# A change to a kernel

A Trainium2 kernel in Tile for eight cores. Each change is traced through the code before it is run; then its result is given, and at the end why.

## The inputs

From the reference program:

~~~python
kernel_name = 'mk_recurrent_d2_jaxref_r8_a46f0c'
~~~

The reference program's inputs, by name, type and shape, before any split over the cores:

~~~text
L0_attn_hidden_states: bfloat16 [8, 512, 256]
L0_attn_Wq: bfloat16 [256, 2048]
L0_attn_Wk: bfloat16 [256, 1024]
L0_attn_Wv: bfloat16 [256, 1024]
L0_attn_Wg: bfloat16 [256, 8]
L0_attn_Wc: bfloat16 [2048, 256]
L0_attn_bc: bfloat16 [256]
L0_ffn_Wr: bfloat16 [32, 256]
L0_ffn_br: bfloat16 [32]
L0_ffn_W1: bfloat16 [32, 128, 256]
L0_ffn_W2: bfloat16 [32, 256, 128]
L0_ffn_Ws1: bfloat16 [256, 256]
L0_ffn_Ws2: bfloat16 [256, 256]
L1_attn_Wu: bfloat16 [256, 256]
L1_attn_bu: bfloat16 [256]
L1_attn_Wv: bfloat16 [256, 256]
L1_attn_bv: bfloat16 [256]
L1_attn_Wg1: bfloat16 [64, 256]
L1_attn_bg1: bfloat16 [64]
L1_attn_Wg2: bfloat16 [256, 64]
L1_attn_bg2: bfloat16 [256]
L1_attn_conv_w: bfloat16 [256, 1, 3]
L1_attn_conv_b: bfloat16 [256]
L1_ffn_w_router: bfloat16 [256, 16]
L1_ffn_we1: bfloat16 [16, 256, 128]
L1_ffn_we3: bfloat16 [16, 256, 128]
L1_ffn_we2: bfloat16 [16, 128, 256]
L1_ffn_ws1: bfloat16 [256, 512]
L1_ffn_ws3: bfloat16 [256, 512]
L1_ffn_ws2: bfloat16 [512, 256]
~~~

## The kernel

This version passes the check below.

~~~python
import contextlib
from concourse import mybir
import concourse.bass as bass
from concourse.masks import make_identity
BF = mybir.dt.bfloat16
F32 = mybir.dt.float32
AF = mybir.ActivationFunctionType
ALU = mybir.AluOpType
AX = mybir.AxisListType
PSUM = bass.MemoryType.PSUM
DRAM = bass.MemoryType.DRAM
def input_shard_spec():
    return {"L0_attn_hidden_states": (("core_a", "core_b", "hbm"), None, None)}
def kernel(tc, ins, outs):
    nc = tc.nc
    V, S, G, T = nc.vector, nc.scalar, nc.gpsimd, nc.tensor
    out = outs[0]
    def evac(eng, dst, src):
        if eng == "V":
            V.tensor_copy(dst, src)
        else:
            S.activation(dst, src, AF.Copy)
    pools = contextlib.ExitStack()
    with (
        tc.tile_pool(name="w", bufs=1) as w,
        tc.tile_pool(name="wk", bufs=2) as wk,
        tc.tile_pool(name="dr", bufs=1, space=DRAM) as dr,
        tc.tile_pool(name="psC", bufs=2, space=PSUM) as psC,
        tc.tile_pool(name="psD", bufs=1, space=PSUM) as psD,
        pools,
    ):
        pj = contextlib.ExitStack()
        psP = pj.enter_context(tc.tile_pool(name="psP", bufs=4, space=PSUM))
        def A(name="A"):
            return psA.tile([128, 1024], F32, tag="A", name=name)
        def C(name="C"):
            return psC.tile([128, 512], F32, tag="C", name=name)
        def D(i, name="D", bf=False):
            return psD.tile([128, 1024] if bf else [128, 512], BF if bf else F32, tag="D%d" % i, name=name)
        def Cb(name="Cb"):
            return psC.tile([128, 1024], BF, tag="C", name=name)
        def W(shape, dt, name, tag=None):
            return w.tile(shape, dt, name=name, tag=tag or name)
        def load(name, shape, ap, tag=None):
            t = W(shape, BF, name, tag)
            nc.sync.dma_start(out=t[:], in_=ap)
            return t
        def load_T(name, src, rows, cols):
            t = W([128, cols // 128, rows], BF, name)
            nc.sync.dma_start_transpose(out=t[:], in_=src[:, :])
            return t
        x_in = ins["L0_attn_hidden_states"]
        xb = load("xb", [128, 4, 256], x_in.rearrange("o (a p) c -> p (o a) c", p=128))
        wg = load("wg", [128, 2, 8], ins["L0_attn_Wg"].rearrange("(k p) n -> p k n", p=128))
        wrT = load_T("wrT", ins["L0_ffn_Wr"], 32, 256)
        br = W([128, 32], BF, "br")
        nc.vector.memset(br[:], 0.0)
        nc.sync.dma_start(out=br[0:1, :], in_=ins["L0_ffn_br"].rearrange("(o n) -> o n", o=1))
        wkv = W([128, 2, 2, 1024], BF, "wkv", "t_kv")
        wkk, wv = wkv[:, 0], wkv[:, 1]
        nc.sync.dma_start(out=wkk, in_=ins["L0_attn_Wk"].rearrange("(k p) n -> p k n", p=128))
        wq = load("wq", [128, 2, 2048], ins["L0_attn_Wq"].rearrange("(k p) n -> p k n", p=128), "t_q")
        nc.sync.dma_start(out=wv, in_=ins["L0_attn_Wv"].rearrange("(k p) n -> p k n", p=128))
        Ld = {}
        Ld["wuT"] = load_T("wuT", ins["L1_attn_Wu"], 256, 256)
        Ld["wvT"] = load_T("wvT", ins["L1_attn_Wv"], 256, 256)
        Ld["wg1T"] = W([128, 2, 128], BF, "wg1T")
        nc.vector.memset(Ld["wg1T"][:, :, 64:128], 0.0)
        nc.sync.dma_start_transpose(out=Ld["wg1T"][:, :, 0:64], in_=ins["L1_attn_Wg1"][:, :])
        wg2 = load("wg2", [128, 2, 64], ins["L1_attn_Wg2"].rearrange("(k p) n -> p k n", p=128))
        cwt = load("cwt", [128, 2, 3], ins["L1_attn_conv_w"].rearrange("(k p) o n -> p k (o n)", p=128))
        b4 = W([128, 5, 2], BF, "b4")
        with nc.allow_non_contiguous_dma(reason="small bias loads"):
            for i, n in enumerate(("L1_attn_bu", "L1_attn_bv", "L1_attn_bg2")):
                nc.sync.dma_start(out=b4[:, i, :], in_=ins[n].rearrange("(k p) -> p k", p=128))
            nc.sync.dma_start(out=b4[:, 4, :], in_=ins["L1_attn_conv_b"].rearrange("(k p) -> p k", p=128))
            nc.sync.dma_start(out=b4[0:64, 3, 0:1], in_=ins["L1_attn_bg1"].rearrange("(p o) -> p o", o=1))
        Ld["wr1"] = load("wr1", [128, 2, 16], ins["L1_ffn_w_router"].rearrange("(k p) n -> p k n", p=128))
        w1T = W([128, 2, 32, 128], BF, "w1T")
        nc.sync.dma_start_transpose(out=w1T[:].rearrange("p k e m -> p k (e m)"),
                                    in_=ins["L0_ffn_W1"].rearrange("e m d -> (e m) d"))
        w2T = W([128, 32, 256], BF, "w2T")
        nc.sync.dma_start_transpose(out=w2T[:].rearrange("p e d -> p (e d)").unsqueeze(1),
                                    in_=ins["L0_ffn_W2"].rearrange("e d m -> (e d) m"))
        ident = W([128, 128], BF, "ident")
        make_identity(nc, ident[:])
        ones1 = W([128, 128], BF, "ones1")
        V.memset(ones1[:], 1.0)
        mhalf = W([128, 4], F32, "mhalf")
        V.memset(mhalf[:], -0.5)
        v = W([128, 4, 8, 129], BF, "v", "t_v")
        V.memset(v[:, :, :, 128:129], 1.0)
        offt = W([8, 1], F32, "offt")
        OFF = 6.906768
        V.memset(offt[:], OFF)
        identf = W([8, 8], F32, "identf")
        make_identity(nc, identf[:])
        lg3 = W([128, 512], BF, "lg3")
        G.memset(lg3[:], 0.0)
        sel = W([128, 8, 128], BF, "sel", "go")
        G.memset(sel[:], 0.0)
        for q in range(2):
            G.affine_select(sel[:], sel[:], pattern=[[-1, 8], [0, 128]], compare_op=ALU.not_equal, fill=1.0,
                            base=-32 * q, channel_multiplier=1)
        zr = W([128, 256], F32, "zr")
        V.memset(zr[:], 0.0)
        warm = W([128, 512], BF, "warm", "t_GA")
        V.memset(warm[:], 0.0)
        class LN:
            def __init__(self, src, a0, dst, nm):
                self.src, self.a0, self.dst = src, a0, dst
                self.st = W([128, 2, 6], F32, nm + "st")
                self.mv = W([128, 2, 2], F32, nm + "mv")
                self.rs = W([128, 2], F32, nm + "rs")
            def stats(self, i):
                V.bn_stats(self.st[:, i, :], self.src[:, self.a0 + i, :])
            def aggr(self):
                for i in range(2):
                    V.bn_aggr(self.mv[:, i, :], self.st[:, i, :])
                V.tensor_scalar(self.rs[:], self.mv[:, :, 1], 1e-5, None, op0=ALU.add)
            def rstd(self):
                G.tensor_tensor(self.rs[:], self.rs[:], mhalf[:, 0:2], op=ALU.pow)
            def norm(self):
                for i in range(2):
                    V.tensor_scalar(self.dst[:, self.a0 + i, :], self.src[:, self.a0 + i, :],
                                    self.mv[:, i, 0:1], self.rs[:, i:i + 1], op0=ALU.subtract, op1=ALU.mult)
        def tr_half(src, a0, p):
            for k in range(2):
                for i in range(2):
                    T.transpose(p[:, k * 256 + i * 128:k * 256 + (i + 1) * 128],
                                src[:, a0 + i, k * 128:(k + 1) * 128], ident[:])
        def tr_evac(eng, dst, off, p):
            evac(eng, dst[:, :, off:off + 256], p[:, 0:512].rearrange("p (k t) -> p k t", k=2))
        def flat(t):
            return t.rearrange("p a b -> p (a b)")
        manual = contextlib.ExitStack()
        manual.enter_context(tc.manual_schedule(engines={
            mybir.EngineType.PE, mybir.EngineType.Activation, mybir.EngineType.DVE, mybir.EngineType.Pool}))
        wp = D(0, "warmp")
        for i in range(13):
            T.matmul(wp[:], warm[:, 0:128], warm[:], start=True, stop=True)
        xn = W([128, 4, 256], BF, "xn", "t_xn")
        xT = W([128, 2, 512], BF, "xT0")
        lns = [LN(xb, 2 * hf, xn, "n0%d" % hf) for hf in range(2)]
        for f in ("stats0", "stats1", "aggr", "rstd", "norm"):
            for ln in lns:
                if f[:-1] == "stats":
                    ln.stats(int(f[-1]))
                else:
                    getattr(ln, f)()
        for hf in range(2):
            p = Cb("xTp")
            tr_half(xn, 2 * hf, p)
            tr_evac("VA"[hf], xT, hf * 256, p)
        ga = W([8, 512], F32, "ga", "sa1")[:]
        gm = W([8, 512], F32, "gm", "x1")[:]
        lg = W([8, 512], F32, "lg")
        ng = W([128, 4, 8], F32, "ng")
        GA = W([128, 8, 384], BF, "GA", "t_GA")
        blkA = ((0, 0, 256, 0), (1, 128, 256, 256))
        blkB = ((0, 256, 512, 0), (1, 256, 512, 256), (2, 256, 512, 512), (3, 384, 512, 768))
        gp = C("gp")
        for k in range(2):
            T.matmul(gp[0:8, :], wg[:, k, :], xT[:, k, :], start=k == 0, stop=k == 1)
        S.activation(ga, gp[0:8, :], AF.Abs, bias=offt[:])
        V.tensor_scalar(gm, gp[0:8, :], OFF, 0.0, op0=ALU.add, op1=ALU.min)
        S.activation(ga, ga, AF.Exp, scale=-1.0)
        S.activation(ga, ga, AF.Ln, bias=1.0)
        def fg_scan():
            V.tensor_tensor_scan(lg[:], gm, ga, 0.0, op0=ALU.add, op1=ALU.subtract)
            V.tensor_copy(lg3[0:8, :], lg[:])
            V.tensor_tensor(lg3[32:40, :], lg[:], lg3[0:8, :], op=ALU.subtract)
        ngp = [None]
        def fg_tr():
            ngp[0] = C("ngp")
            for j in range(4):
                T.transpose(ngp[0][:, j * 8:(j + 1) * 8], lg[:, j * 128:(j + 1) * 128], identf[:])
        def fg_ng():
            V.tensor_scalar(ng[:].rearrange("p a b -> p (a b)"), ngp[0][:, 0:32], -1.0, None, op0=ALU.mult)
        def gates(hf, h, ring):
            Gt, blk = (GA, blkA) if hf == 0 else (Ld["GB"], blkB)
            p = D(ring, "lgp")
            T.matmul(p[:, 0:256], sel[:, h, :], lg3[:, hf * 256:(hf + 1) * 256], start=True, stop=True)
            for (j, t0, t1, o) in blk:
                S.activation(Gt[:, h, o:o + t1 - t0], p[:, t0 - hf * 256:t1 - hf * 256], AF.Exp,
                             bias=ng[:, j, h:h + 1])
                if t0 <= j * 128:
                    m = (j + 1) * 128 - t0
                    d = Gt[:, h, o:o + m]
                    G.affine_select(d, d, pattern=[[1, m]], compare_op=ALU.is_ge, fill=0.0,
                                    base=t0 - j * 128, channel_multiplier=-1)
        xnl = W([128, 4, 256], BF, "xnl", "t_xl")
        xn32 = W([128, 4, 256], F32, "xn32", "t_GB")
        xTl = W([128, 2, 512], BF, "xTl", "t_xTl")
        nb = W([128, 4], F32, "nb")
        def rt_lo(hf):
            mv, rs = lns[hf].mv, lns[hf].rs
            n = nb[:, 2 * hf:2 * hf + 2]
            V.scalar_tensor_tensor(n, mv[:, :, 0], -1.0, rs[:], op0=ALU.mult, op1=ALU.mult)
            for i in range(2):
                a = 2 * hf + i
                G.tensor_scalar(xn32[:, a, :], xb[:, a, :], rs[:, i:i + 1], nb[:, a:a + 1],
                                op0=ALU.mult, op1=ALU.add)
                G.tensor_tensor(xnl[:, a, :], xn32[:, a, :], xn[:, a, :], op=ALU.subtract)
        def rt_tr(hf):
            p = Cb("xTlp")
            tr_half(xnl, 2 * hf, p)
            tr_evac("A", xTl, hf * 256, p)
        sg = W([128, 4, 8, 4], F32, "sg")
        sgf = sg[:].rearrange("p a g e -> p (a g e)")
        def rt_mm():
            rp = C("rp")
            for a in range(4):
                o = rp[:, a * 32:(a + 1) * 32]
                for k in range(2):
                    T.matmul(o, xT[:, k, a * 128:(a + 1) * 128], wrT[:, k, :], start=k == 0, stop=False)
                    T.matmul(o, xTl[:, k, a * 128:(a + 1) * 128], wrT[:, k, :], start=False, stop=False)
                T.matmul(o, ones1[:], br[:], start=False, stop=True)
            S.activation(sgf, rp[:, 0:128], AF.Exp, scale=-1.0)
        t4 = W([128, 32, 6], F32, "t4")
        gw = W([128, 4, 8], F32, "gw")
        m8 = W([128, 4, 8], F32, "m8")
        gk = W([128, 4, 8], F32, "gk")
        ms = W([128, 4, 32], F32, "ms")
        m8b = W([128, 4, 8], F32, "m8b")
        ek = W([128, 4, 32], F32, "ek")
        rsum = W([128, 4], F32, "rsum")
        gate = W([128, 4, 32], BF, "gate")
        gT = W([32, 512], BF, "gT")
        gTd = dr.tile([32, 512], BF, name="gTd")
        def rt_1():
            V.tensor_scalar(sgf, sgf, 1.0, None, op0=ALU.add)
            V.reciprocal(sgf, sgf)
        sg3 = sg[:].rearrange("p a g e -> p (a g) e")
        def rt_2():
            V.tensor_tensor(t4[:, :, 0:3], sg3[:, :, 0:3], sg3[:, :, 1:4], op=ALU.add)
            V.tensor_tensor(t4[:, :, 3:5], sg3[:, :, 0:2], sg3[:, :, 2:4], op=ALU.add)
            V.tensor_tensor(t4[:, :, 5:6], sg3[:, :, 0:1], sg3[:, :, 3:4], op=ALU.add)
            V.reduce_max(gw[:].rearrange("p a g -> p (a g)"), t4[:], axis=AX.X)
        def rt_3():
            for a in range(4):
                V.max(m8[:, a, :], gw[:, a, :])
            V.tensor_tensor(gk[:], gw[:], m8[:, :, 3:4].to_broadcast([128, 4, 8]), op=ALU.is_ge)
            V.tensor_tensor(ms[:].rearrange("p a (g e) -> p (a g) e", e=4), sg3,
                            gk[:].rearrange("p a g -> p (a g)").unsqueeze(2).to_broadcast([128, 32, 4]), op=ALU.mult)
        def rt_4():
            for a in range(4):
                V.max(m8b[:, a, :], ms[:, a, :])
            V.tensor_tensor(ek[:], ms[:], m8b[:, :, 5:6].to_broadcast([128, 4, 32]), op=ALU.is_ge)
            V.tensor_tensor(ms[:], ms[:], ek[:], op=ALU.mult)
        def rt_5():
            V.reduce_sum(rsum[:], ms[:], axis=AX.X)
            V.tensor_scalar(rsum[:], rsum[:], 1e-20, None, op0=ALU.add)
            V.reciprocal(rsum[:], rsum[:])
            V.scalar_tensor_tensor(gate[:], ms[:], 2.5, rsum[:].unsqueeze(2).to_broadcast([128, 4, 32]),
                                   op0=ALU.mult, op1=ALU.mult)
        def load_gates(src, e, hf, parts=1):
            t = wk.tile([128, 16, 256], BF, name="gb")
            d = 16 // parts
            for i in range(0, 16, d):
                nc.sync.dma_start(
                    out=t[:, i:i + d, :],
                    in_=src[e + i:e + i + d, hf * 256:(hf + 1) * 256].unsqueeze(0).to_broadcast([128, d, 256]))
            return t
        gbs = {}
        def rt_6():
            gtp = Cb("gtp")
            for a in range(4):
                T.transpose(gtp[0:32, a * 128:(a + 1) * 128], gate[:, a, :], ident[:])
            V.tensor_copy(gT[:], gtp[0:32, 0:512])
            nc.sync.dma_start(out=gTd[:], in_=gT[:])
            gbs[0, 0] = load_gates(gTd, 0, 0, 4)
            gbs[0, 1] = load_gates(gTd, 16, 0)
        bias = W([128, 5, 2], F32, "bias")
        hb = W([128, 2], F32, "hb")
        cwf = W([128, 2, 3], F32, "cwf")
        wg2T = W([128, 2, 128], BF, "wg2T")
        def l1_const():
            V.tensor_copy(bias[:, 0:3, :], b4[:, 0:3, :])
            V.tensor_copy(bias[:, 4, :], b4[:, 4, :])
            V.tensor_copy(bias[0:64, 3, 0:1], b4[0:64, 3, 0:1])
            V.tensor_scalar(hb[:], bias[:, 2, :], 0.5, None, op0=ALU.mult)
            V.tensor_copy(cwf[:], cwt[:])
            wtp = Cb("wtp")
            for k in range(2):
                T.transpose(wtp[0:64, k * 128:(k + 1) * 128], wg2[:, k, :], ident[:])
            V.memset(bias[64:128, 3, 0:1], 0.0)
            V.memset(wg2T[64:128, :, :], 0.0)
            V.tensor_copy(wg2T[0:64, :, :].rearrange("p a b -> p (a b)"), wtp[0:64, 0:256])
        kT = W([128, 8, 512], BF, "kT", "t_kT")
        qT = W([128, 16, 512], BF, "qT", "sh1")
        def proj(eng, dst, wt, hp):
            for i in range(2):
                p = psP.tile([128, 512], F32, tag="P", name="pj")
                for k in range(2):
                    T.matmul(p[:], wt[:, k, (2 * hp + i) * 128:(2 * hp + i + 1) * 128],
                             xT[:, k, :], start=k == 0, stop=k == 1)
                evac(eng[i], dst[:, 2 * hp + i, :], p[:])
        def proj_v(eng, a):
            for i in range(2):
                p = psP.tile([128, 512], F32, tag="P", name="vp")
                for k in range(2):
                    T.matmul(p[:], xT[:, k, a * 128:(a + 1) * 128],
                             wv[:, k, i * 512:(i + 1) * 512], start=k == 0, stop=k == 1)
                evac(eng[i], v[:, a, 4 * i:4 * i + 4, 0:128], p[:].rearrange("p (h d) -> p h d", d=128))
        def gA(h):
            return lambda: gates(0, h, 1)
        rt_lo(0)
        rt_lo(1)
        tiles = [(proj, kT, wkk, i) for i in range(4)] + [(proj, qT, wq, i) for i in range(8)] + \
            [(proj_v, a) for a in range(4)]
        engs = ["VV", "VV", "AA", "AA"] + ["VA", "VA", "VA", "AA", "VA", "AA", "VA", "AA"] + ["VA"] * 4
        steps = {1: [fg_scan], 3: [fg_tr, fg_ng], 4: [lambda: rt_tr(0)], 5: [lambda: rt_tr(1)], 6: [rt_mm], 7: [rt_1],
                 8: [rt_2, gA(0)], 9: [rt_3], 10: [rt_4], 11: [rt_5, gA(1)], 13: [rt_6], 15: [l1_const]}
        for n, (t, e) in enumerate(zip(tiles, engs)):
            t[0](e, *t[1:])
            for f in steps.get(n, ()):
                f()
        manual.close()
        pj.close()
        psA = pools.enter_context(tc.tile_pool(name="psA", bufs=2, space=PSUM))
        Ld["GB"] = W([128, 8, 896], BF, "GB", "t_GB")
        SC = 1.0 / (128.0 ** 0.5)
        yTs = {}
        def attn_S(hf, h, r):
            p = A("S")
            if hf == 0:
                a = wk.tile([128, 2, 384], BF, name="at0", tag="at", bufs=4)
                for r in range(2):
                    for (j, t0, t1, o) in blkA:
                        T.matmul(p[:, r * 512 + o:r * 512 + o + t1 - t0], kT[:, h, j * 128:(j + 1) * 128],
                                 qT[:, 2 * h + r, t0:t1], start=True, stop=True)
                S.activation(a[:], p[:].rearrange("p (r n) -> p r n", r=2)[:, :, 0:384], AF.Square, scale=SC)
                V.tensor_tensor(a[:], a[:], GA[:, h, :].unsqueeze(1).to_broadcast([128, 2, 384]), op=ALU.mult)
                return [a[:, 0, :], a[:, 1, :]]
            a = wk.tile([128, 896], BF, name="at1", tag="at", bufs=4)
            for (j, t0, t1, o) in blkB:
                T.matmul(p[:, o:o + t1 - t0], kT[:, h, j * 128:(j + 1) * 128],
                         qT[:, 2 * h + r, t0:t1], start=True, stop=True)
            S.activation(a[:], p[:, 0:896], AF.Square, scale=SC)
            V.tensor_tensor(a[:], a[:], Ld["GB"][:, h, :], op=ALU.mult)
            return [a[:]]
        def attn_V(hf, h, a):
            if h == 0:
                yTs[hf] = wk.tile([128, 8, 4, 128], BF, name="yT", bufs=1)
            yT = yTs[hf]
            blk = blkA if hf == 0 else blkB
            yb = wk.tile([128, 2, 2, 128], BF, name="yb", bufs=4)
            rn = wk.tile([128, 2, 2], F32, name="rn")
            for i in range(2):
                it = 2 * hf + i
                p = C("y")
                for r in range(2):
                    for (j, t0, t1, o) in blk:
                        if j > it:
                            continue
                        c = o + it * 128 - t0
                        T.matmul(p[:, r * 129:(r + 1) * 129], a[r][:, c:c + 128], v[:, j, h, :],
                                 start=j == 0, stop=j == it)
                pv = p[:, 0:258].rearrange("p (c d) -> p c d", d=129)
                V.tensor_scalar(rn[:, i, :], pv[:, :, 128], 1e-6, None, op0=ALU.add)
                V.reciprocal(rn[:, i, :], rn[:, i, :])
                V.tensor_tensor(yb[:, i, :, :], pv[:, :, 0:128],
                                rn[:, i, :].unsqueeze(2).to_broadcast([128, 2, 128]), op=ALU.mult)
            nc.sync.dma_start_transpose(out=yT[:, h, :, :], in_=yb[:].rearrange("p i r d -> p (i r d)"))
        def moe0_up(hf, g):
            n = 4 if g < 8 else 2
            p = A("h")
            for i in range(n):
                for k in range(2):
                    l = w1T[:, k, 4 * g + i, :] if g < 8 else Ld["ws1T"][:, k, i * 128:(i + 1) * 128]
                    T.matmul(p[:, i * 256:(i + 1) * 256], l, xT[:, k, hf * 256:(hf + 1) * 256],
                             start=k == 0, stop=k == 1)
            q = wk.tile([128, 1024], BF, name="q", bufs=4)
            r = wk.tile([128, 1024], BF, name="r", bufs=3)
            if hf == 0 and g % 2:
                V.tensor_scalar(r[:, 0:n * 256], p[:, 0:n * 256], 0.0, None, op0=ALU.max)
            else:
                S.activation(r[:, 0:n * 256], p[:, 0:n * 256], AF.Relu)
            V.tensor_tensor(q[:, 0:n * 256], r[:, 0:n * 256], r[:, 0:n * 256], op=ALU.mult)
            if g < 8:
                o = 4 * (g % 4)
                G.tensor_tensor(q[:], q[:], gbs[hf, g // 4][:, o:o + 4, :].rearrange("p a b -> p (a b)"), op=ALU.mult)
            return q
        accs = {}
        def moe0_down(hf, g, q):
            if g == 0:
                accs[hf] = D(hf, "acc")
            acc = accs[hf]
            n = 4 if g < 8 else 2
            for i in range(n):
                for a in range(2):
                    T.matmul(acc[:, a * 256:(a + 1) * 256], q[:, i * 256 + a * 128:i * 256 + (a + 1) * 128],
                             w2T[:, 4 * g + i, :] if g < 8 else Ld["ws2T"][:, i, :],
                             start=g == 0 and i == 0 and a == 0, stop=g == 8 and i == n - 1,
                             skip_group_check=True)
        x1 = W([128, 4, 256], F32, "x1")
        zT = W([128, 2, 514], BF, "zT", "t_xTl")
        xn1 = W([128, 4, 256], BF, "xn1", "t_xl")
        cTd = dr.tile([16, 512], BF, name="cTd")
        cT = W([16, 512], BF, "cT")
        cwp = W([128, 2, 128], BF, "cwp")
        go = W([128, 2, 512], BF, "go")
        kc0 = W([128, 2, 256], F32, "kc0")
        cbs = {}
        def chain(hf):
            sl = wk.tile([128, 2, 256], F32, name="sl", bufs=1)
            ln = LN(x1, 2 * hf, xn1, "n1%d" % hf)
            xh = x1[:, 2 * hf:2 * hf + 2, :]
            if hf == 0:
                S.activation(flat(sl[:]), accs[hf][:], AF.Silu)
                yield
                p = D(hf, "wcp")
            else:
                p = C("wcp")
            def wc_mm(c):
                for h in range(16):
                    T.matmul(p[:, c * 256:(c + 1) * 256], yTs[hf][:, h // 2, 2 * c + h % 2, :], Ld["wc"][:, h, :],
                             start=h == 0, stop=h == 15)
            def resid(c):
                V.tensor_tensor(sl[:, c, :], p[:, c * 256:(c + 1) * 256], sl[:, c, :], op=ALU.mult)
                V.tensor_tensor(x1[:, 2 * hf + c, :], sl[:, c, :], x1[:, 2 * hf + c, :], op=ALU.add)
                ln.stats(c)
            wc_mm(0)
            yield
            if hf == 1:
                S.activation(flat(sl[:]), accs[hf][:], AF.Silu)
            wc_mm(1)
            G.tensor_tensor(xh, sl[:], Ld["bc"][:].unsqueeze(1).to_broadcast([128, 2, 256]), op=ALU.mult)
            G.tensor_tensor(xh, xh, xb[:, 2 * hf:2 * hf + 2, :], op=ALU.add)
            yield
            resid(0)
            if hf == 0:
                yield
            if hf == 0:
                V.memset(zT[:, :, 0:1], 0.0)
                V.memset(cwp[:], 0.0)
                V.memset(zT[:, :, 513:514], 0.0)
            resid(1)
            ln.aggr()
            yield
            ln.rstd()
            yield
            if hf == 0:
                yield
                yield
            ln.norm()
            yield
            p = D(hf, "xTp1", True)
            tr_half(xn1, 2 * hf, p)
            if hf == 0:
                yield
            tr_evac("A", zT, 1 + hf * 256, p)
            yield
            rp = D(hf, "rp1")
            for a in range(2):
                t0 = 1 + (2 * hf + a) * 128
                for k in range(2):
                    T.matmul(rp[:, a * 16:(a + 1) * 16], zT[:, k, t0:t0 + 128], Ld["wr1"][:, k, :],
                             start=k == 0, stop=k == 1)
            yield
            def w2(nm, n=16):
                return wk.tile([128, 2, n], F32, name=nm, bufs=1)
            n8, dd, mk, th = w2("n8", 8), w2("dd"), w2("mk"), w2("th")
            lo = rp[:, 0:32].rearrange("p (a e) -> p a e", a=2)
            for a in range(2):
                V.max(n8[:, a, :], lo[:, a, :])
            V.tensor_tensor(dd[:], lo, n8[:, :, 0:1].to_broadcast([128, 2, 16]), op=ALU.subtract)
            V.tensor_tensor(mk[:], lo, n8[:, :, 3:4].to_broadcast([128, 2, 16]), op=ALU.is_ge)
            yield
            S.activation(th[:], dd[:], AF.Tanh, scale=0.5)
            yield
            V.tensor_scalar(dd[:], th[:], -1.0, 1.0, op0=ALU.mult, op1=ALU.add)
            V.reciprocal(dd[:], dd[:])
            V.scalar_tensor_tensor(dd[:], th[:], 1.0, dd[:], op0=ALU.add, op1=ALU.mult)
            V.tensor_tensor(dd[:], dd[:], mk[:], op=ALU.mult)
            rs1 = wk.tile([128, 2], F32, name="rs1", bufs=1)
            V.reduce_sum(rs1[:], dd[:], axis=AX.X)
            V.reciprocal(rs1[:], rs1[:])
            cw = cwp[:, :, 0:16]
            V.scalar_tensor_tensor(cw, dd[:], 0.8, rs1[:].unsqueeze(2).to_broadcast([128, 2, 16]),
                                   op0=ALU.mult, op1=ALU.mult)
            yield
            ctp = D(hf, "ctp", True)
            for a in range(2):
                T.transpose(ctp[:, a * 128:(a + 1) * 128], cwp[:, a, :], ident[:])
            yield
            h = slice(hf * 256, (hf + 1) * 256)
            V.tensor_copy(cT[:, h], ctp[0:16, 0:256])
            nc.sync.dma_start(out=cTd[:, h], in_=cT[:, h])
            cbs[hf] = load_gates(cTd, 0, hf)
            yield
        def l1_attn(hf):
            def R(nm):
                return D(0, nm) if hf == 0 else C(nm)
            z = zT[:, :, 1 + hf * 256:1 + (hf + 1) * 256]
            p = R("hg")
            for k in range(2):
                T.matmul(p[:, 0:256], Ld["wg1T"][:, k, :], z[:, k, :], start=k == 0, stop=k == 1)
            yield
            hg = wk.tile([128, 256], BF, name="hg", bufs=1)
            S.activation(hg[:], p[:, 0:256], AF.Relu, bias=bias[:, 3, 0:1])
            yield
            p = R("g2")
            for m in range(2):
                T.matmul(p[:, m * 256:(m + 1) * 256], wg2T[:, m, :], hg[:], start=True, stop=True)
            yield
            gt = wk.tile([128, 2, 256], F32, name="gt", bufs=1)
            for m in range(2):
                S.activation(gt[:, m, :], p[:, m * 256:(m + 1) * 256], AF.Tanh, bias=hb[:, m:m + 1], scale=0.5)
            yield
            (G if hf == 0 else V).tensor_scalar(gt[:], gt[:], 1.0, 1.0, op0=ALU.mult, op1=ALU.add)
            uv = []
            for u, wt in enumerate((Ld["wuT"], Ld["wvT"])):
                p = R("uv")
                for m in range(2):
                    for k in range(2):
                        T.matmul(p[:, m * 256:(m + 1) * 256], wt[:, k, m * 128:(m + 1) * 128], z[:, k, :],
                                 start=k == 0, stop=k == 1)
                yield
                uv.append(wk.tile([128, 2, 256], F32, name="uv%d" % u, bufs=1))
                for m in range(2):
                    V.scalar_tensor_tensor(uv[u][:, m, :], p[:, m * 256:(m + 1) * 256], bias[:, u, m:m + 1],
                                           gt[:, m, :], op0=ALU.add, op1=ALU.mult)
                yield
            h = slice(hf * 256, (hf + 1) * 256)
            kc = kc0[:] if hf == 0 else Ld["late"][:, 3, :].rearrange("p (m t) -> p m t", m=2)
            for m in range(2):
                V.tensor_tensor_scan(kc[:, m, :], uv[0][:, m, :], zr[:],
                                     0.0 if hf == 0 else kc0[:, m, 255:256], op0=ALU.add, op1=ALU.add)
            yield
            V.scalar_tensor_tensor(go[:, :, h], kc, 0.25, uv[1][:], op0=ALU.mult, op1=ALU.mult)
            yield
        sa1 = W([128, 4, 256], F32, "sa1")
        cvs = {}
        def l1_conv(hf):
            cv = cvs[hf] = Ld["cv"][:, hf, :, :]
            tp = Ld["late"][:, 0, :].rearrange("p (m t) -> p m t", m=2)
            for k in range(2):
                zs = [zT[:, k, hf * 256 + t:hf * 256 + t + 256] for t in range(3)]
                ws = [cwf[:, k, t:t + 1] for t in range(3)]
                G.tensor_scalar(tp[:, 0, :], zs[0], ws[0], bias[:, 4, k:k + 1], op0=ALU.mult, op1=ALU.add)
                G.tensor_scalar(tp[:, 1, :], zs[1], ws[1], 1.0, op0=ALU.mult, op1=ALU.mult)
                G.tensor_tensor(tp[:, 0, :], tp[:, 0, :], tp[:, 1, :], op=ALU.add)
                G.tensor_scalar(tp[:, 1, :], zs[2], ws[2], 1.0, op0=ALU.mult, op1=ALU.mult)
                G.tensor_tensor(cv[:, k, :], tp[:, 0, :], tp[:, 1, :], op=ALU.add)
            yield
        def l1_mix(hf):
            cv = cvs[hf]
            p = C("s1p")
            for c in range(2):
                o = p[:, c * 256:(c + 1) * 256]
                for k in range(2):
                    T.matmul(o, go[:, k, (2 * hf + c) * 128:(2 * hf + c + 1) * 128], Ld["wuT"][:, k, :],
                             start=k == 0, stop=False, skip_group_check=True)
                for k in range(2):
                    T.matmul(o[:, k * 128:(k + 1) * 128], cv[:, k, c * 128:(c + 1) * 128], ident[:],
                             start=False, stop=k == 1, skip_group_check=True)
            yield
            evac("A", flat(sa1[:, 2 * hf:2 * hf + 2, :]), p[:])
            yield
        def moe1_up(t0, n, g):
            ne = 512 // n
            g = order1[n][g]
            z = zT[:, :, 1 + t0:1 + t0 + n]
            p = A("ab")
            sh = g * ne >= 16
            for u in range(2):
                for i in range(ne):
                    x = g * ne + i - (16 if sh else 0)
                    for k in range(2):
                        l = (Ld["s1"], Ld["s3"])[u][:, k, x * 128:(x + 1) * 128] if sh else (Ld["e1"], Ld["e3"])[u][:, x, k, :]
                        T.matmul(p[:, u * 512 + i * n:u * 512 + (i + 1) * n], l, z[:, k, :],
                                 start=k == 0, stop=k == 1)
            r = wk.tile([128, 2, 512], BF, name="r1", tag="r", bufs=3)
            S.activation(r[:, 0, :], p[:, 0:512], AF.Silu)
            S.activation(r[:, 1, :], p[:, 512:1024], AF.Copy, scale=0.2 if sh else 1.0)
            return r
        def moe1_mul(t0, n, g, r):
            ne = 512 // n
            g = order1[n][g]
            q = wk.tile([128, 512], BF, name="q1", tag="q", bufs=4)
            if g * ne < 16:
                c = t0 % 256
                a = r[:, 0, :].rearrange("p (e t) -> p e t", e=ne)
                V.tensor_tensor(a, a, cbs[t0 // 256][:, ne * g:ne * (g + 1), c:c + n], op=ALU.mult)
            V.tensor_tensor(q[:], r[:, 1, :], r[:, 0, :], op=ALU.mult)
            return q
        order1 = {256: list(range(10)), 128: [4, 0, 1, 2, 3]}
        def moe1_down(t0, n, g, q):
            ne = 512 // n
            first, last = g == 0, g == 20 // ne - 1
            g = order1[n][g]
            if first:
                accs["l1", t0] = D(1 if t0 == 256 else 0, "bcc")
            acc = accs["l1", t0]
            for i in range(ne):
                x = g * ne + i
                for a in range(n // 128):
                    o = i * n + a * 128
                    T.matmul(acc[:, a * 256:(a + 1) * 256], q[:, o:o + 128],
                             Ld["e2"][:, x, :] if x < 16 else Ld["s2"][:, x - 16, :],
                             start=first and i == 0 and a == 0, stop=last and i == ne - 1, skip_group_check=True)
        def l1_tail(t0, n):
            acc = accs["l1", t0]
            a0, na = t0 // 128, n // 128
            sl = Ld["late"][:, 2 if t0 == 256 else 1, :].rearrange("p (c d) -> p c d", c=2)
            mine = wk.tile([128, 512], BF, name="mine", tag="yb", bufs=4)
            for c in range(na):
                S.activation(sl[:, c, :], acc[:, c * 256:(c + 1) * 256], AF.Silu)
            yield
            for c in range(na):
                V.tensor_tensor(sl[:, c, :], sl[:, c, :], sa1[:, a0 + c, :], op=ALU.mult)
                V.tensor_tensor(mine[:, c * 256:(c + 1) * 256], sl[:, c, :], x1[:, a0 + c, :], op=ALU.add)
            ev = Ld["every"][:, a0 * 2048:(a0 + na) * 2048].rearrange("p (r f) -> p r f", r=8)
            with tc.collective(replica_groups=[list(range(8))], shared_outs=[ev], sems=1) as cc:
                (recv,) = cc.sems
                inc = cc.remote_dma_broadcast_einops(ev, mine[:, 0:na * 256], remote_sem=recv, repeat="R p f -> S p R f")
                cc.wait_inc(recv, inc, acquire=[ev])
            for c in range(na):
                a = a0 + c
                nc.sync.dma_start(out=out[:, a * 128:(a + 1) * 128, :].rearrange("r p c -> p r c"),
                                  in_=ev.rearrange("p r (a c) -> p r a c", a=na)[:, :, c, :])
            yield
        Ld["wc"] = W([128, 16, 256], BF, "wc")
        def load_wc():
            nc.sync.dma_start(out=Ld["wc"][:], in_=ins["L0_attn_Wc"].rearrange("(h p) n -> p h n", p=128))
            Ld["bc"] = load("bc", [128, 256], ins["L0_attn_bc"].rearrange("(o n) -> o n", o=1).to_broadcast([128, 256]))
        def load_ws():
            Ld["ws1T"] = load_T("ws1T", ins["L0_ffn_Ws1"], 256, 256)
            Ld["ws2T"] = load_T("ws2T", ins["L0_ffn_Ws2"], 256, 256)
        def load_e13(i):
            if i == 0:
                Ld["e1"] = W([128, 16, 2, 128], BF, "e1", "t_q")
                Ld["e3"] = W([128, 16, 2, 128], BF, "e3", "t_kv")
            for m in ("e1", "e3"):
                src = ins["L1_ffn_w" + m]
                for k in range(2):
                    nc.sync.dma_start(out=Ld[m][:, 4 * i:4 * i + 4, k, :],
                                      in_=src[4 * i:4 * i + 4, k * 128:(k + 1) * 128, :].rearrange("e p h -> p e h"))
        def load_e2():
            Ld["e2"] = W([128, 16, 256], BF, "e2", "t_GA")
            nc.sync.dma_start(out=Ld["e2"][:], in_=ins["L1_ffn_we2"].rearrange("e p d -> p e d"))
        def load_ss():
            ss = W([128, 3, 1024], BF, "ss", "t_v")
            Ld["s1"] = ss[:, 0, :].rearrange("p (k n) -> p k n", k=2)
            Ld["s3"] = ss[:, 1, :].rearrange("p (k n) -> p k n", k=2)
            Ld["s2"] = ss[:, 2, :].rearrange("p (k n) -> p k n", k=4)
            for i, k in ((1, 2), (3, 2), (2, 4)):
                nc.sync.dma_start(out=Ld["s%d" % i], in_=ins["L1_ffn_ws%d" % i].rearrange("(k p) n -> p k n", p=128))
            Ld["every"] = W([128, 8192], BF, "every", "sh1")
            Ld["late"] = W([128, 4, 512], F32, "late", "t_kT")
            Ld["cv"] = W([128, 2, 2, 256], BF, "cv", "t_GB")
        def gb_load(hf, i):
            gbs[hf, i] = load_gates(gTd, 16 * i, hf)
        items = [("0", hf, g) for hf in range(2) for g in range(9)]
        items += [("1", 0, 256, g) for g in range(10)]
        items += [("1", 256, 128, g) for g in range(5)] + [("1", 384, 128, g) for g in range(5)]
        N = len(items)
        at, qs, rs = {}, {}, {}
        live = []
        def pump():
            if live:
                try:
                    next(live[0])
                except StopIteration:
                    live.pop(0)
                    pump()
        def values(n):
            if 0 <= n < N and items[n][0] == "0" and items[n][2] < 8:
                attn_V(items[n][1], items[n][2], at.pop(n))
        def down(n):
            if 0 <= n < N:
                it = items[n]
                if it[0] == "0":
                    moe0_down(it[1], it[2], qs.pop(n))
                else:
                    moe1_down(it[1], it[2], it[3], qs.pop(n))
        manual = contextlib.ExitStack()
        manual.enter_context(tc.manual_schedule(engines={mybir.EngineType.SP}))
        late = {"c": chain(1), "a": l1_attn(1), "v0": l1_conv(0), "v1": l1_conv(1), "m0": l1_mix(0), "m1": l1_mix(1),
                "t0": l1_tail(0, 256), "t1": l1_tail(256, 128), "t2": l1_tail(384, 128)}
        plan = {
            (19, 0): "c", (19, 1): "c", (20, 0): "c", (20, 1): "c", (21, 0): "c", (22, 0): "c", (23, 0): "c",
            (23, 1): "c a", (24, 0): "c a v0", (24, 1): "c", (25, 0): "a v1", (25, 1): "c a", (26, 0): "c a",
            (26, 1): "a", (27, 0): "a", (27, 1): "a", (28, 0): "a", (28, 1): "a m0", (29, 0): "m0", (29, 1): "t0", (31, 0): "t0", (31, 1): "m1",
            (32, 0): "m1", (34, 1): "t1", (36, 0): "t1", (N + 1, 1): "t2 t2"}
        def hops(n, k):
            for g in plan.get((n, k), "").split():
                next(late[g])
        for n in range(N + 2):
            it = items[n] if n < N else None
            if n == 2:
                load_wc()
            if n == 4:
                load_ws()
            if n in (3, 5, 7, 9):
                load_e13((n - 3) // 2)
            if n == 19:
                load_ss()
            if n == 5:
                gb_load(1, 0)
            if n == 9:
                gb_load(1, 1)
                load_e2()
            if n == 18:
                while live:
                    pump()
                manual.close()
                manual.enter_context(tc.manual_schedule(engines={
                    mybir.EngineType.PE, mybir.EngineType.Activation, mybir.EngineType.DVE, mybir.EngineType.Pool,
                    mybir.EngineType.SP}))
            if it is not None and it[0] == "0":
                _, hf, g = it
                if g < 8:
                    at[n] = attn_S(hf, g, 0)
                if n < 6:
                    gates(0, n + 2, 1)
                if 3 <= n < 11:
                    gates(1, n - 3, 1)
                qs[n] = moe0_up(hf, g)
                pump()
                values(n - 1)
                pump()
                if g < 8 and hf == 1:
                    at[n] += attn_S(hf, g, 1)
                pump()
                down(n - 2)
            else:
                if it is not None:
                    rs[n] = moe1_up(it[1], it[2], it[3])
                values(n - 1)
                if n - 1 in rs:
                    qs[n - 1] = moe1_mul(*items[n - 1][1:], rs.pop(n - 1))
                hops(n, 0)
                down(n - 2)
                hops(n, 1)
            if n == 10:
                live += [chain(0), l1_attn(0)]
        manual.close()
~~~

## The check

Each version is built for the chip and then run in the instruction-level simulator with its race detector on. The run must end, and the outputs must be finite and agree with the reference within bounds. A version can fail by a data race, a semaphore race, a deadlock, NaN or inf, wrong values, a read of memory that it has not written, or a refusal by the build. The simulator fills memory that was never written with NaN and refuses most reads of bytes that still belong to an earlier tile. Tile gives a tile its slot at its first write; tiles of one tag take their slots in the order in which the code first writes them, while other ready work may be reordered; a deadlock over slots is found when the kernel is built.

## Change 1, to the kernel above

~~~diff
--- before.py
+++ after.py
@@ -184,11 +184,10 @@
             for (j, t0, t1, o) in blk:
                 S.activation(Gt[:, h, o:o + t1 - t0], p[:, t0 - hf * 256:t1 - hf * 256], AF.Exp,
                              bias=ng[:, j, h:h + 1])
-                if t0 <= j * 128:
-                    m = (j + 1) * 128 - t0
-                    d = Gt[:, h, o:o + m]
-                    G.affine_select(d, d, pattern=[[1, m]], compare_op=ALU.is_ge, fill=0.0,
-                                    base=t0 - j * 128, channel_multiplier=-1)
+            o = 0 if hf == 0 else 512
+            d = Gt[:, h, o:o + 384].rearrange("p (b t) -> p b t", t=128)[:, 0:3:2, :]
+            G.affine_select(d, d, pattern=[[0, 2], [1, 128]], compare_op=ALU.is_ge, fill=0.0, base=0,
+                            channel_multiplier=-1)
         xnl = W([128, 4, 256], BF, "xnl", "t_xl")
         xn32 = W([128, 4, 256], F32, "xn32", "t_GB")
         xTl = W([128, 2, 512], BF, "xTl", "t_xTl")
@@ -347,6 +346,7 @@
             blk = blkA if hf == 0 else blkB
             yb = wk.tile([128, 2, 2, 128], BF, name="yb", bufs=4)
             rn = wk.tile([128, 2, 2], F32, name="rn")
+            pv = []
             for i in range(2):
                 it = 2 * hf + i
                 p = C("y")
@@ -357,10 +357,11 @@
                         c = o + it * 128 - t0
                         T.matmul(p[:, r * 129:(r + 1) * 129], a[r][:, c:c + 128], v[:, j, h, :],
                                  start=j == 0, stop=j == it)
-                pv = p[:, 0:258].rearrange("p (c d) -> p c d", d=129)
-                V.tensor_scalar(rn[:, i, :], pv[:, :, 128], 1e-6, None, op0=ALU.add)
-                V.reciprocal(rn[:, i, :], rn[:, i, :])
-                V.tensor_tensor(yb[:, i, :, :], pv[:, :, 0:128],
+                pv.append(p[:, 0:258].rearrange("p (c d) -> p c d", d=129))
+                V.tensor_scalar(rn[:, i, :], pv[i][:, :, 128], 1e-6, None, op0=ALU.add)
+            V.reciprocal(rn[:], rn[:])
+            for i in range(2):
+                V.tensor_tensor(yb[:, i, :, :], pv[i][:, :, 0:128],
                                 rn[:, i, :].unsqueeze(2).to_broadcast([128, 2, 128]), op=ALU.mult)
             nc.sync.dma_start_transpose(out=yT[:, h, :, :], in_=yb[:].rearrange("p i r d -> p (i r d)"))
         def moe0_up(hf, g):
@@ -716,8 +717,8 @@
                     at[n] = attn_S(hf, g, 0)
                 if n < 6:
                     gates(0, n + 2, 1)
-                if 3 <= n < 11:
-                    gates(1, n - 3, 1)
+                for h in {4: (0,), 5: (1,), 6: (2,), 7: (3,), 8: (4, 5), 9: (6,), 10: (7,)}.get(n, ()):
+                    gates(1, h, 1)
                 qs[n] = moe0_up(hf, g)
                 pump()
                 values(n - 1)
~~~

### Trace

1. Hunks in order.
 (a) `gates`: the per-block `G.affine_select` under `if t0 <= j * 128` becomes one select after the loop, over a strided view of `Gt[:, h, o:o + 384]`. Buffers: `GA` (tag t_GA) and `Ld["GB"]` (tag t_GB).
 (b) `attn_V`: `pv` becomes a list. Each half keeps its own add. The reciprocal is one instruction over `rn[:]`, and the two multiplies move into a second loop. Buffers: `rn`, `yb`, and the two tag "C" PSUM tiles (psC, bufs=2).
 (c) Main loop: the calls `gates(1, h, 1)` move from n = 3..10 to a table at n = 4..10. Buffers: PSUM tag D1 (bufs=1), `Ld["GB"]`, `sel`, `lg3`.

2. (a), first half. Does the view cover exactly the diagonal blocks of `GA`? `blkA = ((0, 0, 256, 0), (1, 128, 256, 256))`. The old select for j=0 had t0=0, m=128, columns 0..127, base 0. For j=1 it had t0=128, m=128, columns 256..383, base 128-128=0. The new view with o=0 splits 384 columns into three blocks of 128. `[:, 0:3:2, :]` takes blocks 0 and 2, which are columns 0..127 and 256..383. They are the same elements.

3. (a), second half. For hf=1, `blkB` has j=0 with 256 <= 0 false and j=1 with 256 <= 128 false. Then j=2 has t0=256, m=128, columns 512..639, base 0; j=3 has t0=384, m=128, columns 768..895, base 0. The new o=512 gives columns 512..895, with blocks 0 and 2 at 512..639 and 768..895. These match too, and 512+384=896 is the row width of `GB`, so nothing runs past the end.

4. (a), the predicate. The old value was t - p with `pattern=[[1, m]]` and `channel_multiplier=-1`. The new pattern `[[0, 2], [1, 128]]` gives 0·b + t - p, so each block has its own restarted t. Both bases were 0, so one base serves both.
 Is the operand legal? It is [128, 2, 128] bf16 in SBUF, with steps 256 and 1 inside one partition and the partition in dim 0. That meets the partition-step rule of the Trainium skill's SBUF page. Pool touches no PSUM here. A two-level pattern with a zero step already builds in `pattern=[[-1, 8], [0, 128]]` on the 3-D `sel`. The name `o` is rebound only after the loop has used it.

5. (a), ordering. The select reads columns written by the j=0 and j=1 (or j=2 and j=3) activations and now comes after all of them. The reader `V.tensor_tensor(a[:], a[:], GA[:, h, :]...)` comes later in code for each h. Tile tracks these read and write dependencies through the tile's accesses. In place, input and output views are identical, so each element is read and rewritten at its own address. In the first manual section, Pool has one instruction in place of two, still behind the ACT instructions that feed it and before nothing that feeds them. This closes.

6. (b), values. Each `V.tensor_scalar(rn[:, i, :], pv[i][:, :, 128], 1e-6, ...)` writes two of the four floats of `rn`, so both pairs are written before `V.reciprocal(rn[:], rn[:])` reads all [128, 2, 2]. The multiply for i takes `pv[i]` and `rn[:, i, :]`. Python's `p` is rebound at i=1, but the list holds the i=0 view. The inner loop uses r, j and c and does not disturb `pv`. `yb` is written in full before the transpose DMA. Arithmetic per element is unchanged.

7. (b), slots. Could holding both C tiles lock up? Tag C has two slots. For head h: y(h,0) and y(h,1). y(h,0) is now released only after the second-loop multiply, which needs the reciprocal, which needs the add on y(h,1), which needs y(h,1) written. So y(h,1) must obtain a slot while y(h,0) is live.
 The other slot is held by y(h-1,1). Its release needs only head h-1's multiply, whose inputs are y(h-1,0), y(h-1,1) and `rn`, all allocated earlier. At h=0 the previous C tile is `wtp`, released by its `V.tensor_copy`. No third tile is needed by one head, so two slots suffice if nothing else of tag C is first written between y(h,0) and y(h,1) and held.

8. (b), other users of C in that span. `gates` uses `D(ring, "lgp")` with ring 1. `chain(0)` takes `p = D(hf, "wcp")`, and its later tiles are all D. `l1_attn(0)` has `R` returning `D(0, nm)`. The holders `C("wcp")` in `chain(1)`, C in `l1_attn(1)` and `C("s1p")` in `l1_mix` start from plan key (19, 0). The last `attn_V` is `values(16)` at n=17, since item 17 has g=8. No outside C tile falls inside an `attn_V` pair. Closed.

9. (b), banks. The DVE reads y(h,0) while TensorE writes y(h,1). Each C tile is [128, 512] fp32, 2 KiB, one whole bank, so they are different banks. The Trainium skill's PSUM page says a collision needs the same bank and quadrant. The matmul groups r=0 and r=1 within a bank still finish one after another, as the r loop is outside j. When the slot is reused, the next `start=j == 0` write waits on the tile's release after the multiply. `rn` (2 slots) and `yb` (4 slots) keep their shapes and pools. Each DVE instruction has at most one PSUM tensor input.

10. (c), coverage. The table gives 4:0, 5:1, 6:2, 7:3, 8:4 and 5, 9:6, 10:7, so all eight heads appear once. The first reader is `attn_S(1, h, 0)` at n = 9+h. Head 0 is made at n=4 and read at 9; head 5 at 8 and read at 14; head 6 at 9 and read at 15; head 7 at 10 and read at 16. Every producer precedes its reader in code.

11. (c), tag D1. At n=4 gates(0,6) then gates(1,0) take D1 in turn; at n=8 gates(1,4) then gates(1,5). Each `lgp` is released after its four or two activations, which need only `ng` and the slot of `GB`. The accumulator `accs[1] = D(1, "acc")` comes at `down(9)`, n=11, after the last gate at n=10. `accs[0]` is on D0. So a held accumulator never stands before a gate tile.

12. (c), shared tags. `GB` shares t_GB with `xn32`, whose readers are the Pool instructions of `rt_lo` before the loop; a later first write only loosens that. `sel` shares tag "go" with `go`, which `l1_attn(0)` writes only after `live += [...]` at the end of n=10. The last reader of `sel` is still gates(1,7) at n=10, before that.
 `load_e2` at n=9 waits for `GA`, whose last uses are gates(0,7) at n=5 and attn_S(0,7) at n=7. Neither depends on an SP transfer issued after it. So the SP order carries no cycle.

13. Weighing. The hunks preserve elements, predicates, producer order and slot sufficiency. The riskiest access is the second live C tile in `attn_V`; it is closed by `tc.tile_pool(name="psC", bufs=2, space=PSUM)` together with `p = D(hf, "wcp")` for hf=0, which keeps other holders off tag C until n=19. A small doubt remains over the stepped slice `0:3:2` in the builder. The forecast is a pass.

Verdict before the run: it passes the check (chance of passing: 91 in 100).

### Result

The version passed the check.

## Why change 1 passed

A near version deadlocked:

~~~text
concourse.bass_interp.DeadlockException: Deadlock detected!
Tile ss_1665 (needed by I-1666, InstDMACopy from kernel.py::651) is waiting for a slot of tag 't_v' of pool 'w' (bufs=1); all of that tag's slots are held by v_157.
Tile lgp_1204 (needed by I-1205, InstMatmult from kernel.py::183) is waiting for a slot of tag 'D1' of pool 'psD' (bufs=1); all of that tag's slots are held by acc_1187.
Tile go_516 (needed by I-1641, InstTensorScalarPtr from kernel.py::533) is waiting for a slot of tag 'go' (without tag= or offset=, a tile's tag is its name) of pool 'w' (bufs=1); all of that tag's slots are held by sel_168.
[cut]
~~~

From that version to this one:

~~~diff
--- before.py
+++ after.py
@@ -718,6 +718,6 @@
                 if n < 6:
                     gates(0, n + 2, 1)
-                if 6 <= n < 14:
-                    gates(1, n - 6, 1)
+                for h in {4: (0,), 5: (1,), 6: (2,), 7: (3,), 8: (4, 5), 9: (6,), 10: (7,)}.get(n, ()):
+                    gates(1, h, 1)
                 qs[n] = moe0_up(hf, g)
                 pump()
~~~

The easiest place to break is tag `D1` of `psD` (bufs=1), shared by each gate tile `p = D(ring, "lgp")` and the accumulator `accs[hf] = D(hf, "acc")` for hf=1. That accumulator is first written at `down(9)`, n=11. The new table ends with `10: (7,)`, so every gate tile comes first. The unchanged kernel was kept safe by `if 3 <= n < 11`, which also ends at n=10.

The near version used `if 6 <= n < 14`, so heads 6 and 7 came at n=12 and 13, behind the accumulator. Its message says `lgp_1204` waits for `D1`, held by `acc_1187`.

The likely cycle: the accumulator needs `down(17)` at n=19. In the manual PE order that stands behind `hops(19, 0)`, whose `wc_mm(0)` reads `yTs[1]` for all eight heads. Those need the late heads' `GB`, hence the blocked `lgp`. The waits of `go` on `sel_168` and of `ss` on `v_157` follow from unfinished gates and `attn_V`.

The rule, from the text of the check and the message: a one-slot tag serves tiles in code order, so a tile must not stand behind a holder whose release depends on it. The changed `affine_select` covers the same diagonal blocks, and `psC` with bufs=2 holds both `y` tiles.

On a chip. No chip run of this version is shown, and a pass in the simulator leaves that open.

The trace in hindsight. The forecast was right. Step 11 decided it, placing the `D1` accumulator at n=11, after the last gate at n=10. Step 11 is false in a detail: the activations "need only `ng` and the slot of `GB`". They also read `p`, whose matmul reads `sel` and `lg3`, and for hf=0 they write `GA`. The conclusion is unaffected. Step 7 says that at h=0 the previous C tile is `wtp`; that holds only for hf=0. For hf=1 it is the second `y` tile of head 7 of hf=0, which its own multiply releases, so two slots still suffice. Step 13 put the greatest risk on the second live C tile; the near version's message shows `D1` as a place that did fail. The pass settles the doubt in step 13 over the slice `0:3:2`, and that two C slots suffice here, for the build and the simulator.

To carry over. When calls that take a one-slot PSUM tag are moved between loop trips, find the trip at which a long-lived accumulator first takes that tag, and check that each call its completion depends on comes before it in the code.
